# A change to a kernel

A Trainium2 kernel in raw Bass. Each change is traced through the code before it is run; then its result is given, and at the end why.

## The inputs

From the reference program:

~~~python
kernel_name = 'mk_metaformer_d1_conv_nhwc128_2ec4f1'
~~~

The reference program's inputs, by name, type and shape:

~~~text
x: float32 [4, 32, 128, 128]
L0_conv_key_w: float32 [1, 16, 16, 9, 2]
L0_conv_key_skip_w: float32 [1, 16]
L0_conv_key_skip_b: float32 [16]
L0_conv_query_w: float32 [1, 16, 16, 9, 2]
L0_conv_query_skip_w: float32 [1, 16]
L0_conv_query_skip_b: float32 [16]
L0_conv_value_w: float32 [1, 16, 16, 9, 2]
L0_conv_value_skip_w: float32 [1, 16]
L0_conv_value_skip_b: float32 [16]
L0_conv_proj_w: float32 [16, 1, 32, 17, 2]
L0_conv_proj_skip_w: float32 [16, 1]
L0_conv_proj_skip_b: float32 [1]
L0_conv_norm1_g: float32 [1]
L0_conv_norm1_b: float32 [1]
L0_conv_attn_norm_g: float32 [1]
L0_conv_attn_norm_b: float32 [1]
L0_conv_norm2_g: float32 [1]
L0_conv_norm2_b: float32 [1]
L0_conv_mixer_w1: float32 [1, 1, 32, 17, 2]
L0_conv_mixer_skip_w1: float32 [1, 1]
L0_conv_mixer_skip_b1: float32 [1]
L0_conv_mixer_norm_g1: float32 [1]
L0_conv_mixer_norm_b1: float32 [1]
L0_conv_mixer_w2: float32 [1, 1, 32, 17, 2]
L0_conv_mixer_skip_w2: float32 [1, 1]
L0_conv_mixer_skip_b2: float32 [1]
L0_conv_mixer_norm_g2: float32 [1]
L0_conv_mixer_norm_b2: float32 [1]
L0_conv_mixer_out_g: float32 [1]
L0_conv_mixer_out_b: float32 [1]
L0_ffn_W: float32 [128, 128]
L0_ffn_V: float32 [128, 128]
L0_ffn_gamma: float32 [128]
L0_ffn_beta: float32 [128]
~~~

## The kernel

This version passes the check below. Parts that the changes do not touch are left out, as marked.

~~~python
from contextlib import ExitStack
import numpy as np
import concourse.bass as bass
from concourse import mybir
F32 = mybir.dt.float32
I32 = mybir.dt.int32
ALU = mybir.AluOpType
ACT = mybir.ActivationFunctionType
AX = mybir.AxisListType
NT, H, W = 128, 128, 128
NB, TB = 4, 32
NH, HG = 16, 4
MH, MW = 32, 16
MODES = MW * 2 * MH
LH, LW = 16, 8
NF = 65
PIX = H * W
LN_C_EPS, EPS = 1e-6, 1e-5
XC = 8
XR = H // XC
LN_DVE, LN_POOL = 4, 6
G4 = NT // 4
P2_T = 12
P2_MOVE = 128
LN2_ACT = (4, 3)
LAG_P2, LAG_M2 = 5, 7
MIX_RING = 5
PROD_DVE, PROD_POOL = 32, 20
LAG_LN, LAG_TR, LAG_MV, LAG_W, LAG_WX, LAG_BN = 6, 7, 8, 9, 10, 12
STEPS, BURN = 16, 8
GUESS = 0.5
Q = H // STEPS
CHUNKS = TB * Q
GR = NB
TOL = 1e-5
FUNCS = [("c", 0), ("c", 32)] + [("c", k) for k in range(1, 32)] + [("s", k) for k in range(1, 33)]
COS = {k: i for i, (f, k) in enumerate(FUNCS) if f == "c"}
SIN = {k: i for i, (f, k) in enumerate(FUNCS) if f == "s"}
SCALARS = ["norm1_g", "attn_norm_g", "attn_norm_b", "norm2_g", "norm2_b", "mixer_norm_g1",
           "mixer_norm_b1", "mixer_norm_g2", "mixer_out_g", "mixer_out_b", "mixer_skip_w1",
           "mixer_skip_b1", "mixer_skip_w2"]
ROW_AT = {n: (i, 1) for i, n in enumerate(SCALARS)}
for _i, _n in enumerate(["query_skip_w", "key_skip_w", "value_skip_w", "proj_skip_w"]):
    ROW_AT[_n] = (len(SCALARS) + NH * _i, NH)
ROW_W = len(SCALARS) + 4 * NH
ROW_AT["mixer_w1"] = (ROW_W, MH * 17 * 2)
ROW_AT["mixer_w2"] = (ROW_W + MH * 17 * 2, MH * 17 * 2)
ROW_N = ROW_W + 2 * MH * 17 * 2
def constants():
    n = np.arange(128)
    def func(f, k):
        a = 2 * np.pi * n * k / 128
        return np.cos(a) if f == "c" else np.sin(a)
# ... lines 54 to 89 left out
CONST, CONST_AT = constants()
def metaformer(nc, t, out):
# ... lines 92 to 95 left out
    with ctx:
        def sb(name, shape, dt=F32):
            return ctx.enter_context(nc.sbuf_tensor(name, shape, dt))
        def sem(name):
            return ctx.enter_context(nc.semaphore(name))
        PS = ctx.enter_context(nc.psum_tensor("PS", [128, 8, 512], F32))
        CST = sb("CST", [128, CONST.shape[1]])
        def const(name):
            a, n = CONST_AT[name]
            return CST[:, a:a + n]
        ident, basis, gram_fn, edge_fn = const("ident"), const("basis"), const("gram"), const("edge")
        row_modes, col_modes, basis17 = const("row_modes"), const("col_modes"), const("basis17")
        def const_on(name, n):
            a = CONST_AT[name][0]
            return CST[:, a:a + n]
# ... lines 111 to 113 left out
        BIG2 = sb("BIG2", [128, PIX])
        BIG3 = sb("BIG3", [128, PIX])
        SML = sb("SML", [128, 2624])
        FLAG = sb("FLAG", [1, 1], I32)
        def flat(a):
            n = 1
            for k in a.shape:
                n *= k
            names = "abcde"[:len(a.shape)]
            v = a.rearrange(" ".join(names) + " -> (" + " ".join(names) + ")") if len(names) > 1 else a
            return v.unsqueeze(0)
# ... lines 125 to 127 left out
        x_w = BIG2[:, :].rearrange("w (h t) -> w h t", t=NT)
        a0 = BIG2[:, :].rearrange("h (t w) -> h t w", w=W)
        rx = BIG2[:, 0:4096].rearrange("f (j t) -> f j t", t=NT)
        u_re = BIG2[:, 4096:6144].rearrange("m (n t) -> m n t", t=NT)
        u_im = BIG2[:, 6144:8192].rearrange("m (n t) -> m n t", t=NT)
        u_p = BIG2[:, 8192:10240].rearrange("m (n t) -> m n t", t=NT)
        u_q = BIG2[:, 10240:12288].rearrange("m (n t) -> m n t", t=NT)
        wr = BIG2[:, 12288:16384].rearrange("p (g w v h) -> p g w v h", g=4, v=2, h=MH)
        row_var = BIG3[:, 2816:2944]
        vr = BIG3[:, 2944:3072]
        p1 = BIG3[:, 0:NF * NT].rearrange("h (f t) -> h f t", t=NT)
        wcp = BIG3[0:NH, 8320:8320 + 1088 + 3 * 288 + 2]
        w_proj = wcp[:, 0:1088].rearrange("n (h w v) -> n h w v", h=MH, v=2)
        w_val = wcp[:, 1088:1376].rearrange("n (h w v) -> n h w v", h=LH, v=2)
        w_key = wcp[:, 1376:1664].rearrange("n (h w v) -> n h w v", h=LH, v=2)
        w_qry = wcp[:, 1664:1952].rearrange("n (h w v) -> n h w v", h=LH, v=2)
        wy = BIG3[0:NH, 10276:11300].rearrange("n (w v h) -> n w v h", v=2, h=MH)
        wtmp = BIG3[0:NH, 11300:11812].rearrange("n (w h) -> n w h", h=MH)
        aqk = BIG3[:, 12352:12416].rearrange("m (k n) -> m k n", n=NH)
        mqk = BIG3[:, 12320:12352].rearrange("m (k n) -> m k n", n=NH)
        wqk = BIG3[:, 12288:12304]
        qk_c = BIG3[0:NH, 7600:8112].rearrange("n (k w h) -> n k w h", k=4, h=LH)
        mqt = BIG3[:, 11940:11956]
        xlow = BIG3[:, 11300:11556].rearrange("t (v w h) -> t v w h", v=2, w=LW)
        xlow_t = BIG3[:, 11556:11812].rearrange("m (v t) -> m v t", v=2)
        edge_t = BIG3[0:64, 11812:11940]
        pswv = BIG3[:, 12304:12320]
        PRM = BIG3[:, 12544:12544 + ROW_N]
        gf = BIG3[:, 12416:12544]
        row_sum = BIG3[:, 14800:15312].rearrange("w (k t) -> w k t", t=NT)
        edge_x = BIG3[:, 11956:12212].rearrange("w (k t) -> w k t", t=NT)
        t0 = BIG3[:, 14800:15824]
        prob_t = BIG3[:, 15824:16336].rearrange("p (g t) -> p g t", g=4)
        scr = BIG3[:, 0:512].rearrange("t (n s) -> t n s", s=TB)
# ... lines 162 to 168 left out
        g_c = BIG3[:, 2080:2112]
        smax = BIG3[:, 2112:2128]
        ssum = BIG3[:, 2128:2144]
        cx = BIG3[:, 2144:3168]
        sq_dump = BIG3[:, 0:1024]
        xrep = BIG3[:, 4096:8192].rearrange("p (b w v h) -> p b w v h", b=4, v=2, h=MH)
        def prod(n):
            hg, b = n // 4, n % 4
            v = BIG2[:, 4096 + 2048 * b:6144 + 2048 * b] if hg % 2 else (
                BIG2[:, 2048 * b:2048 * b + 2048] if b < 2 else BIG3[:, 4096 + 2048 * b:6144 + 2048 * b])
            return v.rearrange("p (a w v h) -> p a w v h", a=2, v=2, h=MH)
        x_mix = BIG3[:, 5632:5632 + 512 * MIX_RING].rearrange("t (k w h) -> t k w h", k=MIX_RING, h=H)
        zt = BIG3[0:64, 0:4096].rearrange("k (t p) -> k t p", p=32)
        ta1 = BIG3[:, 4096:8192].rearrange("k (g n) -> k g n", n=H)
        y_m = BIG3[:, 8192:9216]
        ma = BIG3[:, 9216:10240]
# ... lines 185 to 196 left out
        def wx(g):
            v = BIG3[:, :].rearrange("d (b h t) -> d b h t", b=NB, t=TB)
            return v[:, 4 * g // TB, :, 4 * g % TB:4 * g % TB + 4]
        ts = SML[:, 0:1024]
        ln_w = SML[:, 0:1024].rearrange("w (k n) -> w k n", k=2)
        start_a = SML[:, 0:1024].rearrange("d (q t) -> d q t", q=Q)
        start_b = SML[:, 1600:2624].rearrange("d (q t) -> d q t", q=Q)
# ... lines 204 to 220 left out
        def s(name):
            if name not in scn:
                scn[name] = len(scn)
                assert len(scn) <= 54
            return sc[:, scn[name]:scn[name] + 1]
        def prm(name):
            a, n = ROW_AT[name]
            return PRM[:, a:a + n]
        def modes(a):
            return a.rearrange("t (w v h) -> t w v h", v=2, h=MH)
        z3_1 = BIG3[:, 4096:5632].rearrange("t (w k h) -> t w k h", k=3, h=MH)
        z3_2 = BIG3[:, 9216:10752].rearrange("t (w k h) -> t w k h", k=3, h=MH)
        wy_rows = nc.dram_tensor("wy_rows", [NH, MODES], F32).ap()
        sems = {}
        def S(name):
            if name not in sems:
                sems[name] = sem(name)
            return sems[name]
        def bank(k):
            return PS[:, k, :]
        cx_ps = PS[:, 0:2, :].rearrange("t a n -> t (a n)")
        y_ps = PS[:, 2:4, :].rearrange("t a n -> t (a n)")
        modes_ps = PS[:, 4:6, :].rearrange("t a n -> t (a n)")
# ... lines 244 to 247 left out
        def four(x, n):
            u, j = n // 2, n % 2
            return x[:, 8 * u:8 * u + 8, :].rearrange("h (a j t) w -> h a j (t w)", a=2, j=2)[:, :, j, :]
        def four_at(n):
            t = 8 * (n // 2) + 2 * (n % 2)
            return [t, t + 1, t + 4, t + 5]
        def halves(k):
            return bank(k).rearrange("h (a x) -> h a x", a=2)
        def emptied(e, name, n):
            if (n + 1) // 2:
                e.wait_ge(S(name + "_act"), (n + 1) // 2)
            if n // 2:
                e.wait_ge(S(name + "_dve"), n // 2)
        def empty(e, name, n0, n1, move):
            act = e is scalar_engine
            for n in range(n0, n1):
                if (n % 2 == 0) == act:
                    e.wait_ge(S(name + "_filled"), n + 1)
                    move(e, n).then_inc(S(name + ("_act" if act else "_dve")), 1)
        def copy(e, o, i):
            return e.activation(o, i, ACT.Copy) if e is scalar_engine else e.tensor_copy(o, i)
        def move_col(e, n):
            return copy(e, x_w[:, 4 * n:4 * n + 4, :].rearrange("w h t -> w (h t)"), bank(n % 4))
        def move_p1(e, n):
            k = P1_N[n]
            return copy(e, p1[:, :, 7 * n:7 * n + k],
                        PS[:, n % 4, 0:NF * k].rearrange("h (t f) -> h f t", f=NF))
        def move_rx(e, n):
            return copy(e, rx[:, 4 * n:4 * n + 4, :].rearrange("f j t -> f (j t)"), bank(n % 4))
        def move_zt(base):
            return lambda e, n: copy(e, zt[:, :, 4 * n:4 * n + 4],
                                     PS[0:64, base + n % 4, :].rearrange("k (p t) -> k t p", p=4))
        def move_ta(ta, base):
            return lambda e, n: copy(e, ta[:, 4 * n:4 * n + 4, :].rearrange("k g n -> k (g n)"),
                                     bank(base + n % 4))
        def move_p2(e, n):
            k = P2_N[n]
            return copy(e, p2[:, :, P2_T * n:P2_T * n + k],
                        PS[:, 6 + n % 2, 0:33 * k].rearrange("w (t f) -> w f t", f=33))
        def move_lnw(e, n):
            return copy(e, ln_w[:, n % 2].rearrange("w (h t) -> w t h", t=4),
                        bank(n % 2).rearrange("w (t h) -> w t h", t=4))
        def at(states, g, j):
            return states[:, :, bass.ds(j, 1), TB * g:TB * g + TB]
        def start(g):
            return start_a[:, :, TB * g:TB * g + TB].unsqueeze(2)
        def sums(g, dj):
            return PS[:, g + GR * dj, 0:Q * TB].rearrange("d (q j t) -> d q j t", q=Q, t=TB)
# ... lines 296 to 316 left out
        def _(sp):
            sp.dma_start(ident, t["const"][:, 0:128]).then_inc(S("ident_in"), 16)
            for c in range(XC):
                rows = slice(XR * c, XR * c + XR)
                sp.dma_start(x_t[:, rows, :], x_tok[:, rows, :]).then_inc(S(f"x_in{c}"), 16)
            sp.dma_start(CST[:, 128:], t["const"][:, 128:]).then_inc(S("const_in"), 16)
            for name, (a, n) in ROW_AT.items():
                sp.dma_start(PRM[:, a:a + n], flat(t[name]).to_broadcast([128, n])).then_inc(S("prm"), 16)
            sp.dma_start(wcp[:, 0:1088], t["proj_w"].rearrange("n o h w v -> n (o h w v)")).then_inc(S("w_in"), 16)
            for name, a in (("value_w", 1088), ("key_w", 1376), ("query_w", 1664)):
                sp.dma_start(wcp[:, a:a + 288], t[name].rearrange("o n h w v -> n (o h w v)")).then_inc(S("w_in"), 16)
            sp.dma_start(wcp[:, 1952:1953], t["value_skip_w"].rearrange("o n -> n o")).then_inc(S("w_in"), 16)
            sp.dma_start(wcp[:, 1953:1954], t["proj_skip_w"]).then_inc(S("w_in"), 16)
            sp.dma_start(w_t, t["W"]).then_inc(S("w_in"), 16)
            sp.dma_start(v_t, t["V"]).then_inc(S("w_in"), 16)
            sp.dma_start(s("gamma"), t["gamma"].unsqueeze(1)).then_inc(S("w_in"), 16)
            sp.dma_start(s("beta"), t["beta"].unsqueeze(1)).then_inc(S("w_in"), 16)
            sp.wait_ge(S("wy"), 4)
            sp.dma_start(wy_rows, wy.rearrange("n w v h -> n (w v h)")).then_inc(S("wy_out"), 16)
            sp.wait_ge(S("wy_out"), 16)
            sp.wait_ge(S("p1_filled"), len(P1_N))
            sp.wait_ge(S("edge_x"), 1)
            for hg in range(NH // HG):
                for n in range(HG):
                    sp.dma_start(wr[TB * n:TB * n + TB, hg].rearrange("s w v h -> s (w v h)"),
                                 wy_rows[HG * hg + n:HG * hg + n + 1, :].to_broadcast([TB, MODES])).then_inc(S("rep"), 16)
            sp.wait_ge(S("ts"), 1)
            sp.wait_ge(S("rx_filled"), 8)
            for b in range(NB):
                for n in range(HG):
                    sp.dma_start(xrep[TB * n:TB * n + TB, b].rearrange("s w v h -> s (w v h)"),
                                 ts[TB * b:TB * b + TB, :]).then_inc(S("rep"), 16)
            sp.wait_ge(S("y_filled"), 1)
            for g in range(G4):
                if g >= 3:
                    sp.wait_ge(S("xa"), g - 2)
                sp.dma_start(stage[:, g % 3, :, :],
                             x_row[:, 4 * g:4 * g + 4, :]).then_inc(S(f"stage_in{g % 3}"), 16)
            for g in range(G4):
                sp.wait_ge(S("result"), g + 1)
                sp.dma_start(out_row[:, 4 * g:4 * g + 4, :],
                             a0[:, 4 * g:4 * g + 4, :]).then_inc(S("stored"), 16)
            sp.wait_ge(S("stored"), 16 * G4)
        SMALL_IN = 10
        @block.gpsimd
        def _(pool):
            seq = [0]
            def link(ins):
                seq[0] += 1
                ins.then_inc(S("pool_seq"), 1)
                pool.wait_ge(S("pool_seq"), seq[0])
# ... lines 368 to 378 left out
            last.then_inc(S("qk_c"), 1)
            def b(part, lo=None, w=MW):
                v = w_proj[:, :, 1:1 + w, part] if lo is None else w_proj[:, lo, 1:1 + w, part]
                return v.rearrange("n h w -> n w h")
            def a(part, k):
                return w_val[:, 8 * k:8 * k + 8, 1:9, part].rearrange("n h w -> n w h")
            for part in range(2):
                link(pool.tensor_scalar(wy[:, :, part, :], b(part), wv, None, ALU.mult))
            for k, lo in enumerate(lows):
                tk = wtmp[:, 0:LW, 8 * k:8 * k + 8]
                for part, (p, q, op) in ((0, (0, 0, ALU.add)), (0, (1, 1, ALU.subtract)),
                                      (1, (0, 1, ALU.add)), (1, (1, 0, ALU.add))):
                    o = wy[:, 0:LW, part, lo]
                    link(pool.tensor_tensor(tk, b(p, lo, LW), a(q, k), ALU.mult))
                    link(pool.tensor_tensor(o, o, tk, op))
                for part in range(2):
                    o = wy[:, 0:LW, part, lo]
                    link(pool.tensor_scalar(tk, a(part, k), ps, None, ALU.mult))
                    pool.tensor_tensor(o, o, tk, ALU.add).then_inc(S("wy"), 1)
                    pool.wait_ge(S("wy"), 2 * k + part + 1)
            pool.wait_ge(S("m_low"), 1)
            mb = mqk[:, 1, :].unsqueeze(2).to_broadcast([128, NH, NT])
            xb = [xlow_t[:, k, :].unsqueeze(1).to_broadcast([128, NH, NT]) for k in range(2)]
            pool.tensor_tensor(u_p, mb, xb[1], ALU.mult).then_inc(S("u_prod"), 1)
            pool.tensor_tensor(u_q, mb, xb[0], ALU.mult).then_inc(S("u_prod"), 1)
            for hg in range(NH // HG):
                if hg == 0:
                    pool.wait_ge(S("rep"), 16 * 32)
                    pool.wait_ge(S("g_filled"), 1)
                    pool.wait_ge(S("s_filled"), 1)
                if hg >= 2:
                    pool.wait_ge(S("prod_used"), hg - 1)
                pool.tensor_tensor(prod(4 * hg + 3)[:, 0, :, 1, :], xrep[:, 3, :, 1, :], wr[:, hg, :, 0, :],
                                   ALU.mult).then_inc(S("prod_pool"), 1)
                for b in range(NB):
                    pool.tensor_tensor(prod(4 * hg + b)[:, 1, :, 1, :], xrep[:, b, :, 0, :], wr[:, hg, :, 1, :],
                                       ALU.mult).then_inc(S("prod_pool"), 1)
            pool.wait_ge(S("prod_dve"), PROD_DVE)
            pool.wait_ge(S("prod_pool"), PROD_POOL)
            for g in range(32):
                if g >= MIX_RING:
# ... lines 420 to 455 left out
        def _(pe):
            def mm(o, l, rhs, start=True, stop=True, **k):
                return pe.matmul(o, l, rhs, start=start, stop=stop, **k)
            def tr(o, i):
                n = i.partition_size() if callable(i.partition_size) else i.partition_size
                return pe.matmul(o, i, ident[0:n, 0:n], is_transpose=True, start=True, stop=True)
            def gram(n):
                emptied(pe, "col", n + 1)
                for h in range(4 * n, 4 * n + 4):
                    last = mm(PS[:, 7, 0:128], x_w[:, h, :], x_w[:, h, :], h == 0, h == H - 1)
                return last
# ... lines 467 to 507 left out
            for j in range(8):
                if j >= 4:
                    emptied(pe, "rx", j - 3)
                for half in range(2):
                    o = PS[64 * half:64 * half + 64, j % 4, :]
                    f = 32 * half + 4 * j
                    last = mm(o, gram_fn, p1[:, f:f + 4, :])
                last.then_inc(S("rx_filled"), 1)
                if j == 4:
                    pe.wait_ge(S("xlow"), 1)
                    tr(PS[:, 4, 0:128], xlow[:, 0, :, :])
                    tr(PS[:, 4, 128:256], xlow[:, 1, :, :]).then_inc(S("xlow_filled"), 1)
            emptied(pe, "rx", 8)
            pe.wait_ge(S("gf"), 1)
            for j in range(32):
                mm(PS[:, 7, 0:128], rx[:, j, :], rx[:, j, :], j == 0, False)
            pe.wait_ge(S("edge_t"), 1)
            mm(PS[:, 7, 0:128], edge_t, edge_t, False, True).then_inc(S("g_filled"), 1)
            pe.wait_ge(S("g_s"), 1)
            tr(PS[:, 6, 384:512], g_s).then_inc(S("g_t_filled"), 1)
            pe.wait_ge(S("u"), 1)
            for part, u in enumerate((u_re, u_im)):
                for b in range(NB):
                    tb = slice(TB * b, TB * b + TB)
                    last = mm(PS[tb, 5, :], xlow_t[:, part, tb], u[:, :, tb], part == 0, part == 1,
                              skip_group_check=True)
            last.then_inc(S("s_filled"), 1)
            def attend(hg):
                for a in range(2):
                    pe.wait_ge(S("prod_dve"), 8 * hg + 4 * a + 4)
                    pe.wait_ge(S("prod_pool"), 5 * hg + 4 * a + 1)
                    for k in range(2):
                        for b in range(NB):
                            tb = slice(TB * b, TB * b + TB)
                            rhs = prod(4 * hg + b)[:, a, 8 * k:8 * k + 8, :, :].rearrange("p w v h -> p (w v h)")
                            last = mm(PS[tb, 2 + k, :], prob_t[:, hg, tb], rhs, hg == 0 and a == 0,
                                      hg == 3 and a == 1, skip_group_check=True)
                return last
# ... lines 546 to 549 left out
            pe.wait_ge(S("prob_t"), 1)
            attend(0).then_inc(S("prod_used"), 1)
            pe.wait_ge(S("cbd"), 1)
            tr(PS[:, 6, 0:128], cbd).then_inc(S("c_filled"), 1)
            attend(1).then_inc(S("prod_used"), 1)
            pe.wait_ge(S("cft"), 1)
            tr(PS[:, 6, 128:256], cft)
# ... lines 557 to 565 left out
            def transposes(i, z3, n, zb):
                if n % 4 == 0:
                    pe.wait_ge(S(f"z3_{i}"), n // 4 + 1)
                for p in range(4 * n, 4 * n + 4):
                    part, w = p // 16, p % 16
                    last = tr(PS[0:64, zb + n % 4, 128 * (p % 4):128 * (p % 4) + 128], z3[:, w, 1 - part:3 - part, :])
                last.then_inc(S(f"zt{i}_filled"), 1)
            def rows(i, ta, tb):
                for n in range(8):
                    if n >= 4:
                        emptied(pe, f"ta{i}", n - 3)
                    for g in range(4 * n, 4 * n + 4):
                        last = mm(PS[:, tb + n % 4, 128 * (g % 4):128 * (g % 4) + 128],
                                  zt[:, 4 * g:4 * g + 4, :], fr[0:64, :])
                    last.then_inc(S(f"ta{i}_filled"), 1)
# ... lines 581 to 602 left out
            def pair(u, ta, banks, filled):
                for a in range(2):
                    for j in range(2):
                        rows = slice(64 * j, 64 * j + 64)
                        last = mm(PS[:, banks[j], 256 * a:256 * a + 256], ta[rows, 2 * u + a, :],
                                  block_w[rows, 256 * j:256 * j + 256])
                        if a:
                            last.then_inc(S(filled), 1)
# ... lines 611 to 640 left out
            def skip_factors(n):
                if n == 4:
                    pe.wait_ge(S("dg2"), 1)
                    mm(PS[:, 3, 128:256], ones, dg)
                    pe.wait_ge(S("z0"), 1)
                    tr(PS[0:64, 3, 256:384], z0).then_inc(S("z0t_filled"), 1)
                if n == 7:
                    pe.wait_ge(S("z0t"), 1)
                    mm(PS[:, 3, 384:512], fr[0:64, :], z0t).then_inc(S("g0_filled"), 1)
# ... lines 650 to 694 left out
            def judge(p):
                pe.wait_ge(S("gap"), 1)
                tr(PS[0:1, 0, 0:128], s("gap")).then_inc(S("gap_filled"), 1)
# ... lines 698 to 706 left out
        def _(act):
            def load_table(function):
                act.activation(sc[0:1, 59:60], ident[0:1, 0:1], function)
            roots = [0]
            def root(o, i):
                roots[0] += 1
                act.wait_ge(S("root_of"), roots[0])
                act.activation(o, i, ACT.Sqrt).then_inc(S("root"), 1)
# ... lines 715 to 726 left out
            act.activation(w_t, PS[:, 5, 0:128], ACT.Copy)
            act.activation(v_t, PS[:, 5, 128:256], ACT.Copy).then_inc(S("wt"), 1)
            root(s("s1"), s("rt"))
            act.wait_ge(S("s1"), 1)
            empty(act, "p1", 0, len(P1_N), move_p1)
            act.wait_ge(S("t0"), 1)
            act.activation(ts, modes_ps, ACT.Copy, scale=s("s1")).then_inc(S("ts"), 1)
            empty(act, "rx", 0, 8, move_rx)
            load_table(ACT.Exp)
            act.wait_ge(S("s_shift"), 1)
            act.activation(prob, scr, ACT.Exp).then_inc(S("s_exp"), 1)
            act.wait_ge(S("pt_filled"), 1)
            act.activation(prob_t.rearrange("p g t -> p (g t)"), bank(4), ACT.Copy).then_inc(S("prob_t"), 1)
            load_table(ACT.Sqrt)
            act.wait_ge(S("cx_filled"), 1)
            act.activation(cx, cx_ps, ACT.Copy).then_inc(S("cx"), 1)
            act.wait_ge(S("cx"), 1)
            act.activation(sq_dump, cx, ACT.Square, accum_out=s("p_cx")).then_inc(S("p_cx"), 1)
            act.wait_ge(S("ma"), 1)
            act.activation(ztmp, ma, ACT.Square, accum_out=s("p_ma")).then_inc(S("p_ma"), 1)
            root(s("al"), s("rt"))
            root(s("rm"), s("rt"))
# ... lines 749 to 822 left out
        def _(dve):
            seq = [0]
            def link(ins):
                seq[0] += 1
                ins.then_inc(S("dve_seq"), 1)
                dve.wait_ge(S("dve_seq"), seq[0])
            TT, TS, STT = dve.tensor_tensor, dve.tensor_scalar, dve.scalar_tensor_tensor
            roots = [0]
            def ask_root(i, eps):
                TS(s("rt"), i, eps, None, ALU.add).then_inc(S("root_of"), 1)
            def inv_root(o, i, eps, times=None):
                ask_root(i, eps)
                take_root(o, times)
            def take_root(o, times=None):
                roots[0] += 1
                dve.wait_ge(S("root"), roots[0])
                link(dve.reciprocal(o, o))
                if times is not None:
                    link(TT(o, o, times, ALU.mult))
            def ln_rows(c, src, rows):
                for row in rows:
                    last = dve.bn_stats(ln_st[:, c % 2, row, :], src[:, XR * c + row, :])
                return last
            def ln_moments(c, src, rows, eps, keep):
                st = ln_st[:, c % 2]
                link(ln_rows(c, src, rows))
                d, m, dd, v = ln_tmp[:, 4, :], ln_tmp[:, 2 + c % 2, :], ln_tmp[:, 5, :], ln_tmp[:, 6, :]
                TT(m, st[:, :, 1], st[:, :, 4], ALU.add)
                TT(v, st[:, :, 2], st[:, :, 5], ALU.add)
                link(TT(d, st[:, :, 1], st[:, :, 4], ALU.subtract))
                TS(v, v, 1.0 / W, None, ALU.mult)
                link(STT(dd, d, 0.25, d, ALU.mult, ALU.mult))
                keep = keep[:, XR * c:XR * c + XR] if keep is not None else d
                link(TT(keep, dd, v, ALU.add))
                TS(ln_tmp[:, c % 2, :], keep, eps, None, ALU.add).then_inc(S("root_of"), 1)
            def ln_coefs(c, done):
                roots[0] += 1
                dve.wait_ge(S("root"), roots[0])
                rs, b = ln_r[:, XR * c:XR * c + XR], ln_b[:, XR * c:XR * c + XR]
                link(dve.reciprocal(rs, rs))
                STT(b, ln_tmp[:, 2 + c % 2, :], -0.5, rs, ALU.mult, ALU.mult).then_inc(S(done), 1)
                dve.wait_ge(S(done), c + 1)
# ... lines 865 to 884 left out
            dve.wait_ge(S("gf_filled"), 1)
            dve.tensor_copy(gf, PS[:, 7, 0:NT]).then_inc(S("gf"), 1)
            dve.wait_ge(S("wt"), 1)
            wq, wk = prm("query_skip_w"), prm("key_skip_w")
# ... lines 889 to 895 left out
                link(TT(mqk[:, part, :], mqk[:, part, :], mqt, op))
            link(TT(mqk[:, 0, :], mqk[:, 0, :], wqk, ALU.subtract))
            link(TS(mqk[:, :, :], mqk[:, :, :], 128.0, None, ALU.mult))
            emptied(dve, "col", 32)
            for k in range(8):
                empty(dve, "p1", 2 * k, 2 * k + 2, move_p1)
                half = slice(64 * (k % 2), 64 * (k % 2) + 64)
# ... lines 903 to 905 left out
            TT(edge_x[:, 0, :], row_sum[:, 0, :], row_sum[:, 2, :], ALU.subtract)
            TT(edge_x[:, 1, :], row_sum[:, 1, :], row_sum[:, 3, :], ALU.subtract).then_inc(S("edge_x"), 1)
            empty(dve, "p1", 16, len(P1_N), move_p1)
            dve.wait_ge(S("modes_filled"), 1)
            dve.tensor_copy(t0, modes_ps).then_inc(S("t0"), 1)
            dve.wait_ge(S("ts"), 1)
            dve.wait_ge(S("wy"), 4)
            tsm = modes(ts)
            for k, lo in enumerate((slice(0, 8), slice(24, 32))):
                last = dve.tensor_copy(xlow[:, :, :, 8 * k:8 * k + 8],
                                       tsm[:, 0:LW, :, lo].rearrange("t w v h -> t v w h"))
            last.then_inc(S("xlow"), 1)
            empty(dve, "rx", 0, 4, move_rx)
            dve.wait_ge(S("xlow_filled"), 1)
            dve.tensor_copy(xlow_t.rearrange("m v t -> m (v t)"), PS[:, 4, 0:256]).then_inc(S("m_low"), 1)
            empty(dve, "rx", 4, 8, move_rx)
            dve.wait_ge(S("edge_t_filled"), 1)
            dve.tensor_copy(edge_t, PS[0:64, 6, 256:384]).then_inc(S("edge_t"), 1)
            dve.wait_ge(S("m_low"), 1)
            mb = mqk[:, 0, :].unsqueeze(2).to_broadcast([128, NH, NT])
            xb = [xlow_t[:, k, :].unsqueeze(1).to_broadcast([128, NH, NT]) for k in range(2)]
            TT(u_re, mb, xb[0], ALU.mult)
            link(TT(u_im, mb, xb[1], ALU.mult))
            dve.wait_ge(S("g_filled"), 1)
            TS(g_s, PS[:, 7, 0:NT], s("s1"), None, ALU.mult).then_inc(S("g_s"), 1)
            dve.wait_ge(S("u_prod"), 1)
            TT(u_re, u_re, u_p, ALU.subtract)
            dve.wait_ge(S("u_prod"), 2)
            TT(u_im, u_im, u_q, ALU.add).then_inc(S("u"), 1)
            dve.wait_ge(S("g_t_filled"), 1)
            dve.memset(cbd, 0.0)
            for b in range(NB):
# ... lines 938 to 941 left out
            link(TT(stmp, wqk.unsqueeze(2).to_broadcast([128, NH, TB]),
                    g_c.unsqueeze(1).to_broadcast([128, NH, TB]), ALU.mult))
            dve.wait_ge(S("s_filled"), 1)
            link(TT(scr, stmp, PS[:, 5, :].rearrange("t (n s) -> t n s", s=TB), ALU.add))
            link(dve.tensor_reduce(smax, scr, AX.X, ALU.max))
            TT(scr, scr, smax.unsqueeze(2).to_broadcast([128, NH, TB]), ALU.subtract).then_inc(S("s_shift"), 1)
            def product_re(hg, b):
                n = 1 if b == 3 else 2
                TT(prod(4 * hg + b)[:, 0, :, 0:n], xrep[:, b, :, 0:n],
                   wr[:, hg, :, 0:1, :].to_broadcast([128, MW, n, MH]), ALU.mult).then_inc(S("prod_dve"), 1)
            dve.wait_ge(S("rep"), 16 * 32)
            product_re(0, 0)
            dve.wait_ge(S("s_exp"), 1)
            link(dve.tensor_reduce(ssum, prob, AX.X, ALU.add))
            link(dve.reciprocal(ssum, ssum))
            TT(prob, prob, ssum.unsqueeze(2).to_broadcast([128, NH, TB]), ALU.mult).then_inc(S("prob"), 1)
            dve.wait_ge(S("prob"), 1)
            def products(hg, b0=0):
                if hg >= 2:
                    dve.wait_ge(S("prod_used"), hg - 1)
                for b in range(b0, NB):
                    product_re(hg, b)
                for b in range(NB):
                    STT(prod(4 * hg + b)[:, 1, :, 0, :], xrep[:, b, :, 1, :], -1.0, wr[:, hg, :, 1, :],
                        ALU.mult, ALU.mult).then_inc(S("prod_dve"), 1)
            products(0, 1)
            link(TT(stmp, prob, pswv.unsqueeze(2).to_broadcast([128, NH, TB]), ALU.mult))
            link(dve.tensor_reduce(c32, stmp.rearrange("t n s -> t s n"), AX.X, ALU.add))
# ... lines 970 to 974 left out
            dve.wait_ge(S("c_filled"), 1)
            STT(cft, PS[:, 6, 0:NT], s("s1"), ident, ALU.mult, ALU.add).then_inc(S("cft"), 1)
            dve.wait_ge(S("k1_filled"), 1)
            link(dve.tensor_copy(cf, PS[:, 6, 128:256]))
# ... lines 979 to 1144 left out
            def add_z(b, dj, j):
                STT(sums(b, dj), wx_step[:, b, :, bass.ds(j, 1), :], s("bs"), sums(b, dj),
                    ALU.mult, ALU.add).then_inc(S("vy_wx"), 1)
            def sweep(n, k0, j0):
                for dj in range(0 if j0 == 0 else 1, 2):
                    for g in range(GR):
                        dve.wait_ge(S("vy"), GR * (k0 + dj - 1) + g + 1)
                        add_z(g, dj, j0 + dj)
                with dve.Fori(1, (STEPS - j0) // 2) as i:
                    for dj in range(2):
                        for g in range(GR):
                            dve.wait_ge(S("vy"), i * (2 * GR) + (GR * (k0 + dj - 1) + g + 1))
                            add_z(g, dj, i * 2 + (j0 + dj))
            def starts(k):
                for g in range(GR):
                    dve.wait_ge(S("state"), k * GR + (g + 1 - GR))
                    a, b = TB * g, TB * g + TB
                    last = y_s[:, :, STEPS - 1, a:b]
                    dve.tensor_copy(start_a[:, 1:Q, a:b], last[:, 0:Q - 1, :])
                    dve.tensor_copy(start_a[:, 0, a + 1:b], last[:, Q - 1, 0:TB - 1]).then_inc(S("start"), 1)
# ... lines 1165 to 1186 left out
_NAMES = ["x", "L0_conv_key_w", "L0_conv_key_skip_w", "L0_conv_query_w", "L0_conv_query_skip_w",
# ... lines 1188 to 1193 left out
def kernel(**inputs):
# ... lines 1195 to 1198 left out
    for name in _NAMES + ["const"]:
        a = np.ascontiguousarray(CONST if name == "const" else inputs[name])
        arrays[f"in_{name}"] = a
        tensors[name.replace("L0_conv_", "").replace("L0_ffn_", "")] = nc.dram_tensor(
            f"in_{name}", a.shape, mybir.dt.from_np(a.dtype), kind="ExternalInput").ap()
    out = nc.dram_tensor("out_x", inputs["x"].shape, F32, kind="ExternalOutput").ap()
# ... lines 1205 to 1208 left out
~~~

## The check

Each version is built for the chip and then run in the instruction-level simulator with its race detector on. The run must end, and the outputs must be finite and agree with the reference within bounds. A version can fail by a data race, a semaphore race, a deadlock, NaN or inf, wrong values, a read of memory that it has not written, or a refusal by the build. The simulator fills memory that was never written with NaN and refuses most reads of bytes that still belong to an earlier tile.

## Change 1, to the kernel above

~~~diff
--- before.py
+++ after.py
@@ -25,7 +25,9 @@
 LN2_ACT = (4, 3)
 LAG_P2, LAG_M2 = 5, 7
 MIX_RING = 5
-PROD_DVE, PROD_POOL = 32, 20
+POOL_B = [(3, 4)] * 4
+PROD_POOL = sum(b - a for a, b in POOL_B)
+PROD_DVE = NH - PROD_POOL
 LAG_LN, LAG_TR, LAG_MV, LAG_W, LAG_WX, LAG_BN = 6, 7, 8, 9, 10, 12
 STEPS, BURN = 16, 8
 GUESS = 0.5
@@ -128,11 +130,11 @@
         x_w = BIG2[:, :].rearrange("w (h t) -> w h t", t=NT)
         a0 = BIG2[:, :].rearrange("h (t w) -> h t w", w=W)
         rx = BIG2[:, 0:4096].rearrange("f (j t) -> f j t", t=NT)
-        u_re = BIG2[:, 4096:6144].rearrange("m (n t) -> m n t", t=NT)
-        u_im = BIG2[:, 6144:8192].rearrange("m (n t) -> m n t", t=NT)
-        u_p = BIG2[:, 8192:10240].rearrange("m (n t) -> m n t", t=NT)
-        u_q = BIG2[:, 10240:12288].rearrange("m (n t) -> m n t", t=NT)
-        wr = BIG2[:, 12288:16384].rearrange("p (g w v h) -> p g w v h", g=4, v=2, h=MH)
+        u_rr = BIG2[:, 4096:6144].rearrange("m (n t) -> m n t", t=NT)
+        u_ri = BIG2[:, 6144:8192].rearrange("m (n t) -> m n t", t=NT)
+        u_ir = BIG2[:, 8192:10240].rearrange("m (n t) -> m n t", t=NT)
+        u_ii = BIG3[:, 2144:4192].rearrange("m (n t) -> m n t", t=NT)
+        wr = BIG2[:, 10240:16384].rearrange("p (g w k h) -> p g w k h", g=4, k=3, h=MH)
         row_var = BIG3[:, 2816:2944]
         vr = BIG3[:, 2944:3072]
         p1 = BIG3[:, 0:NF * NT].rearrange("h (f t) -> h f t", t=NT)
@@ -141,21 +143,22 @@
         w_val = wcp[:, 1088:1376].rearrange("n (h w v) -> n h w v", h=LH, v=2)
         w_key = wcp[:, 1376:1664].rearrange("n (h w v) -> n h w v", h=LH, v=2)
         w_qry = wcp[:, 1664:1952].rearrange("n (h w v) -> n h w v", h=LH, v=2)
-        wy = BIG3[0:NH, 10276:11300].rearrange("n (w v h) -> n w v h", v=2, h=MH)
-        wtmp = BIG3[0:NH, 11300:11812].rearrange("n (w h) -> n w h", h=MH)
+        wy = BIG3[0:NH, 10276:11812].rearrange("n (w k h) -> n w k h", k=3, h=MH)
+        wtmp = BIG3[0:NH, 15824:16336].rearrange("n (w h) -> n w h", h=MH)
         aqk = BIG3[:, 12352:12416].rearrange("m (k n) -> m k n", n=NH)
         mqk = BIG3[:, 12320:12352].rearrange("m (k n) -> m k n", n=NH)
         wqk = BIG3[:, 12288:12304]
         qk_c = BIG3[0:NH, 7600:8112].rearrange("n (k w h) -> n k w h", k=4, h=LH)
         mqt = BIG3[:, 11940:11956]
-        xlow = BIG3[:, 11300:11556].rearrange("t (v w h) -> t v w h", v=2, w=LW)
-        xlow_t = BIG3[:, 11556:11812].rearrange("m (v t) -> m v t", v=2)
-        edge_t = BIG3[0:64, 11812:11940]
+        mqn = BIG3[:, 11956:11972]
+        xlow = SML[:, 0:256].rearrange("t (v w h) -> t v w h", v=2, w=LW)
+        xlow_t = SML[:, 256:512].rearrange("m (v t) -> m v t", v=2)
+        edge_t = SML[0:64, 512:640]
         pswv = BIG3[:, 12304:12320]
         PRM = BIG3[:, 12544:12544 + ROW_N]
         gf = BIG3[:, 12416:12544]
         row_sum = BIG3[:, 14800:15312].rearrange("w (k t) -> w k t", t=NT)
-        edge_x = BIG3[:, 11956:12212].rearrange("w (k t) -> w k t", t=NT)
+        edge_x = BIG3[:, 11972:12228].rearrange("w (k t) -> w k t", t=NT)
         t0 = BIG3[:, 14800:15824]
         prob_t = BIG3[:, 15824:16336].rearrange("p (g t) -> p g t", g=4)
         scr = BIG3[:, 0:512].rearrange("t (n s) -> t n s", s=TB)
@@ -169,14 +172,13 @@
         g_c = BIG3[:, 2080:2112]
         smax = BIG3[:, 2112:2128]
         ssum = BIG3[:, 2128:2144]
-        cx = BIG3[:, 2144:3168]
+        cx = BIG3[:, 14800:15824]
         sq_dump = BIG3[:, 0:1024]
-        xrep = BIG3[:, 4096:8192].rearrange("p (b w v h) -> p b w v h", b=4, v=2, h=MH)
+        xrep = BIG3[:, 4192:10336].rearrange("p (b w k h) -> p b w k h", b=4, k=3, h=MH)
+        PROD_AT = [(BIG2, 0), (BIG2, 1536), (BIG3, 10336), (BIG3, 2144)] + [(BIG2, 4096 + 1536 * b) for b in range(4)]
         def prod(n):
-            hg, b = n // 4, n % 4
-            v = BIG2[:, 4096 + 2048 * b:6144 + 2048 * b] if hg % 2 else (
-                BIG2[:, 2048 * b:2048 * b + 2048] if b < 2 else BIG3[:, 4096 + 2048 * b:6144 + 2048 * b])
-            return v.rearrange("p (a w v h) -> p a w v h", a=2, v=2, h=MH)
+            tile, a = PROD_AT[n % 8]
+            return tile[:, a:a + 1536].rearrange("p (w k h) -> p w k h", k=3, h=MH)
         x_mix = BIG3[:, 5632:5632 + 512 * MIX_RING].rearrange("t (k w h) -> t k w h", k=MIX_RING, h=H)
         zt = BIG3[0:64, 0:4096].rearrange("k (t p) -> k t p", p=32)
         ta1 = BIG3[:, 4096:8192].rearrange("k (g n) -> k g n", n=H)
@@ -197,7 +199,7 @@
         def wx(g):
             v = BIG3[:, :].rearrange("d (b h t) -> d b h t", b=NB, t=TB)
             return v[:, 4 * g // TB, :, 4 * g % TB:4 * g % TB + 4]
-        ts = SML[:, 0:1024]
+        ts = BIG3[:, 10336:11872].rearrange("t (w k h) -> t w k h", k=3, h=MH)
         ln_w = SML[:, 0:1024].rearrange("w (k n) -> w k n", k=2)
         start_a = SML[:, 0:1024].rearrange("d (q t) -> d q t", q=Q)
         start_b = SML[:, 1600:2624].rearrange("d (q t) -> d q t", q=Q)
@@ -230,7 +232,7 @@
             return a.rearrange("t (w v h) -> t w v h", v=2, h=MH)
         z3_1 = BIG3[:, 4096:5632].rearrange("t (w k h) -> t w k h", k=3, h=MH)
         z3_2 = BIG3[:, 9216:10752].rearrange("t (w k h) -> t w k h", k=3, h=MH)
-        wy_rows = nc.dram_tensor("wy_rows", [NH, MODES], F32).ap()
+        wy_rows = nc.dram_tensor("wy_rows", [NH, 3 * MW * MH], F32).ap()
         sems = {}
         def S(name):
             if name not in sems:
@@ -331,22 +333,22 @@
             sp.dma_start(v_t, t["V"]).then_inc(S("w_in"), 16)
             sp.dma_start(s("gamma"), t["gamma"].unsqueeze(1)).then_inc(S("w_in"), 16)
             sp.dma_start(s("beta"), t["beta"].unsqueeze(1)).then_inc(S("w_in"), 16)
-            sp.wait_ge(S("wy"), 4)
-            sp.dma_start(wy_rows, wy.rearrange("n w v h -> n (w v h)")).then_inc(S("wy_out"), 16)
+            sp.wait_ge(S("wy3"), 2)
+            sp.dma_start(wy_rows, wy.rearrange("n w k h -> n (w k h)")).then_inc(S("wy_out"), 16)
             sp.wait_ge(S("wy_out"), 16)
             sp.wait_ge(S("p1_filled"), len(P1_N))
             sp.wait_ge(S("edge_x"), 1)
             for hg in range(NH // HG):
                 for n in range(HG):
-                    sp.dma_start(wr[TB * n:TB * n + TB, hg].rearrange("s w v h -> s (w v h)"),
-                                 wy_rows[HG * hg + n:HG * hg + n + 1, :].to_broadcast([TB, MODES])).then_inc(S("rep"), 16)
-            sp.wait_ge(S("ts"), 1)
+                    sp.dma_start(wr[TB * n:TB * n + TB, hg].rearrange("s w k h -> s (w k h)"),
+                                 wy_rows[HG * hg + n:HG * hg + n + 1, :].to_broadcast([TB, 3 * MW * MH])).then_inc(S("rep"), 16)
+            sp.wait_ge(S("ts"), 3)
             sp.wait_ge(S("rx_filled"), 8)
             for b in range(NB):
                 for n in range(HG):
-                    sp.dma_start(xrep[TB * n:TB * n + TB, b].rearrange("s w v h -> s (w v h)"),
-                                 ts[TB * b:TB * b + TB, :]).then_inc(S("rep"), 16)
-            sp.wait_ge(S("y_filled"), 1)
+                    sp.dma_start(xrep[TB * n:TB * n + TB, b].rearrange("s w k h -> s (w k h)"),
+                                 ts[TB * b:TB * b + TB].rearrange("t w k h -> t (w k h)")).then_inc(S("rep"), 16)
+            sp.wait_ge(S("ma"), 1)
             for g in range(G4):
                 if g >= 3:
                     sp.wait_ge(S("xa"), g - 2)
@@ -383,36 +385,34 @@
             def a(part, k):
                 return w_val[:, 8 * k:8 * k + 8, 1:9, part].rearrange("n h w -> n w h")
             for part in range(2):
-                link(pool.tensor_scalar(wy[:, :, part, :], b(part), wv, None, ALU.mult))
+                link(pool.tensor_scalar(wy[:, :, 1 + part, :], b(part), wv, None, ALU.mult))
             for k, lo in enumerate(lows):
                 tk = wtmp[:, 0:LW, 8 * k:8 * k + 8]
                 for part, (p, q, op) in ((0, (0, 0, ALU.add)), (0, (1, 1, ALU.subtract)),
                                       (1, (0, 1, ALU.add)), (1, (1, 0, ALU.add))):
-                    o = wy[:, 0:LW, part, lo]
+                    o = wy[:, 0:LW, 1 + part, lo]
                     link(pool.tensor_tensor(tk, b(p, lo, LW), a(q, k), ALU.mult))
                     link(pool.tensor_tensor(o, o, tk, op))
                 for part in range(2):
-                    o = wy[:, 0:LW, part, lo]
+                    o = wy[:, 0:LW, 1 + part, lo]
                     link(pool.tensor_scalar(tk, a(part, k), ps, None, ALU.mult))
                     pool.tensor_tensor(o, o, tk, ALU.add).then_inc(S("wy"), 1)
                     pool.wait_ge(S("wy"), 2 * k + part + 1)
+            wy_re, wy_im = wy[:, :, 1, :], wy[:, :, 2, :]
+            link(pool.tensor_tensor(wy[:, :, 0, :], wy_re, wy_im, ALU.add))
+            pool.tensor_scalar(wy[:, :, 0, :], wy[:, :, 0, :], -1.0, None, ALU.mult).then_inc(S("wy3"), 1)
+            pool.tensor_tensor(wy_im, wy_im, wy_re, ALU.subtract).then_inc(S("wy3"), 1)
             pool.wait_ge(S("m_low"), 1)
-            mb = mqk[:, 1, :].unsqueeze(2).to_broadcast([128, NH, NT])
-            xb = [xlow_t[:, k, :].unsqueeze(1).to_broadcast([128, NH, NT]) for k in range(2)]
-            pool.tensor_tensor(u_p, mb, xb[1], ALU.mult).then_inc(S("u_prod"), 1)
-            pool.tensor_tensor(u_q, mb, xb[0], ALU.mult).then_inc(S("u_prod"), 1)
+            pool.tensor_tensor(u_ir, mqk[:, 1, :].unsqueeze(2).to_broadcast([128, NH, NT]),
+                               xlow_t[:, 0, :].unsqueeze(1).to_broadcast([128, NH, NT]), ALU.mult).then_inc(S("u_pool"), 1)
+            pool.wait_ge(S("rep"), 16 * 32)
+            pool.wait_ge(S("g_filled"), 1)
+            pool.wait_ge(S("s_filled"), 1)
             for hg in range(NH // HG):
-                if hg == 0:
-                    pool.wait_ge(S("rep"), 16 * 32)
-                    pool.wait_ge(S("g_filled"), 1)
-                    pool.wait_ge(S("s_filled"), 1)
                 if hg >= 2:
                     pool.wait_ge(S("prod_used"), hg - 1)
-                pool.tensor_tensor(prod(4 * hg + 3)[:, 0, :, 1, :], xrep[:, 3, :, 1, :], wr[:, hg, :, 0, :],
-                                   ALU.mult).then_inc(S("prod_pool"), 1)
-                for b in range(NB):
-                    pool.tensor_tensor(prod(4 * hg + b)[:, 1, :, 1, :], xrep[:, b, :, 0, :], wr[:, hg, :, 1, :],
-                                       ALU.mult).then_inc(S("prod_pool"), 1)
+                for b in range(*POOL_B[hg]):
+                    pool.tensor_tensor(prod(4 * hg + b), xrep[:, b], wr[:, hg], ALU.mult).then_inc(S("prod_pool"), 1)
             pool.wait_ge(S("prod_dve"), PROD_DVE)
             pool.wait_ge(S("prod_pool"), PROD_POOL)
             for g in range(32):
@@ -525,21 +525,24 @@
             mm(PS[:, 7, 0:128], edge_t, edge_t, False, True).then_inc(S("g_filled"), 1)
             pe.wait_ge(S("g_s"), 1)
             tr(PS[:, 6, 384:512], g_s).then_inc(S("g_t_filled"), 1)
-            pe.wait_ge(S("u"), 1)
-            for part, u in enumerate((u_re, u_im)):
+            pe.wait_ge(S("u_dve"), 2)
+            pe.wait_ge(S("u_pool"), 1)
+            pe.wait_ge(S("u_act"), 1)
+            for n, (part, u) in enumerate(((0, u_rr), (1, u_ri), (1, u_ir), (0, u_ii))):
                 for b in range(NB):
                     tb = slice(TB * b, TB * b + TB)
-                    last = mm(PS[tb, 5, :], xlow_t[:, part, tb], u[:, :, tb], part == 0, part == 1,
+                    last = mm(PS[tb, 5, :], xlow_t[:, part, tb], u[:, :, tb], n == 0, n == 3,
                               skip_group_check=True)
             last.then_inc(S("s_filled"), 1)
             def attend(hg):
+                pe.wait_ge(S("prod_pool"), sum(b - a for a, b in POOL_B[:hg + 1]))
+                pe.wait_ge(S("prod_dve"), 4 * (hg + 1) - sum(b - a for a, b in POOL_B[:hg + 1]))
                 for a in range(2):
-                    pe.wait_ge(S("prod_dve"), 8 * hg + 4 * a + 4)
-                    pe.wait_ge(S("prod_pool"), 5 * hg + 4 * a + 1)
                     for k in range(2):
                         for b in range(NB):
                             tb = slice(TB * b, TB * b + TB)
-                            rhs = prod(4 * hg + b)[:, a, 8 * k:8 * k + 8, :, :].rearrange("p w v h -> p (w v h)")
+                            v = prod(4 * hg + b)[:, 8 * k:8 * k + 8]
+                            rhs = v[:, :, 0::2, :] if a else v[:, :, 1:2, :].to_broadcast([128, 8, 2, MH])
                             last = mm(PS[tb, 2 + k, :], prob_t[:, hg, tb], rhs, hg == 0 and a == 0,
                                       hg == 3 and a == 1, skip_group_check=True)
                 return last
@@ -730,8 +733,16 @@
             act.wait_ge(S("s1"), 1)
             empty(act, "p1", 0, len(P1_N), move_p1)
             act.wait_ge(S("t0"), 1)
-            act.activation(ts, modes_ps, ACT.Copy, scale=s("s1")).then_inc(S("ts"), 1)
+            act.wait_ge(S("wy_out"), 16)
+            for part in range(2):
+                act.activation(ts[:, :, 2 - 2 * part, :], modes(modes_ps)[:, :, part, :], ACT.Copy,
+                               scale=s("s1")).then_inc(S("ts"), 1)
             empty(act, "rx", 0, 8, move_rx)
+            act.wait_ge(S("m_low"), 1)
+            act.wait_ge(S("rx_filled"), 8)
+            for n in range(NH):
+                last = act.activation(u_ii[:, n, :], xlow_t[:, 1, :], ACT.Copy, scale=mqn[:, n:n + 1])
+            last.then_inc(S("u_act"), 1)
             load_table(ACT.Exp)
             act.wait_ge(S("s_shift"), 1)
             act.activation(prob, scr, ACT.Exp).then_inc(S("s_exp"), 1)
@@ -896,6 +907,7 @@
                 link(TT(mqk[:, part, :], mqk[:, part, :], mqt, op))
             link(TT(mqk[:, 0, :], mqk[:, 0, :], wqk, ALU.subtract))
             link(TS(mqk[:, :, :], mqk[:, :, :], 128.0, None, ALU.mult))
+            link(TS(mqn, mqk[:, 1, :], -1.0, None, ALU.mult))
             emptied(dve, "col", 32)
             for k in range(8):
                 empty(dve, "p1", 2 * k, 2 * k + 2, move_p1)
@@ -908,13 +920,12 @@
             empty(dve, "p1", 16, len(P1_N), move_p1)
             dve.wait_ge(S("modes_filled"), 1)
             dve.tensor_copy(t0, modes_ps).then_inc(S("t0"), 1)
-            dve.wait_ge(S("ts"), 1)
-            dve.wait_ge(S("wy"), 4)
-            tsm = modes(ts)
-            for k, lo in enumerate((slice(0, 8), slice(24, 32))):
-                last = dve.tensor_copy(xlow[:, :, :, 8 * k:8 * k + 8],
-                                       tsm[:, 0:LW, :, lo].rearrange("t w v h -> t v w h"))
+            dve.wait_ge(S("ts"), 2)
+            for part in range(2):
+                for k, lo in enumerate((slice(0, 8), slice(24, 32))):
+                    last = dve.tensor_copy(xlow[:, part, :, 8 * k:8 * k + 8], ts[:, 0:LW, 2 - 2 * part, lo])
             last.then_inc(S("xlow"), 1)
+            TT(ts[:, :, 1, :], ts[:, :, 0, :], ts[:, :, 2, :], ALU.add).then_inc(S("ts"), 1)
             empty(dve, "rx", 0, 4, move_rx)
             dve.wait_ge(S("xlow_filled"), 1)
             dve.tensor_copy(xlow_t.rearrange("m v t -> m (v t)"), PS[:, 4, 0:256]).then_inc(S("m_low"), 1)
@@ -924,14 +935,10 @@
             dve.wait_ge(S("m_low"), 1)
             mb = mqk[:, 0, :].unsqueeze(2).to_broadcast([128, NH, NT])
             xb = [xlow_t[:, k, :].unsqueeze(1).to_broadcast([128, NH, NT]) for k in range(2)]
-            TT(u_re, mb, xb[0], ALU.mult)
-            link(TT(u_im, mb, xb[1], ALU.mult))
+            TT(u_rr, mb, xb[0], ALU.mult).then_inc(S("u_dve"), 1)
+            TT(u_ri, mb, xb[1], ALU.mult).then_inc(S("u_dve"), 1)
             dve.wait_ge(S("g_filled"), 1)
             TS(g_s, PS[:, 7, 0:NT], s("s1"), None, ALU.mult).then_inc(S("g_s"), 1)
-            dve.wait_ge(S("u_prod"), 1)
-            TT(u_re, u_re, u_p, ALU.subtract)
-            dve.wait_ge(S("u_prod"), 2)
-            TT(u_im, u_im, u_q, ALU.add).then_inc(S("u"), 1)
             dve.wait_ge(S("g_t_filled"), 1)
             dve.memset(cbd, 0.0)
             for b in range(NB):
@@ -945,25 +952,18 @@
             link(TT(scr, stmp, PS[:, 5, :].rearrange("t (n s) -> t n s", s=TB), ALU.add))
             link(dve.tensor_reduce(smax, scr, AX.X, ALU.max))
             TT(scr, scr, smax.unsqueeze(2).to_broadcast([128, NH, TB]), ALU.subtract).then_inc(S("s_shift"), 1)
-            def product_re(hg, b):
-                n = 1 if b == 3 else 2
-                TT(prod(4 * hg + b)[:, 0, :, 0:n], xrep[:, b, :, 0:n],
-                   wr[:, hg, :, 0:1, :].to_broadcast([128, MW, n, MH]), ALU.mult).then_inc(S("prod_dve"), 1)
+            def products(hg, b0=0, b1=None):
+                if hg >= 2:
+                    dve.wait_ge(S("prod_used"), hg - 1)
+                for b in range(b0, POOL_B[hg][0] if b1 is None else b1):
+                    TT(prod(4 * hg + b), xrep[:, b], wr[:, hg], ALU.mult).then_inc(S("prod_dve"), 1)
             dve.wait_ge(S("rep"), 16 * 32)
-            product_re(0, 0)
+            products(0, 0, 1)
             dve.wait_ge(S("s_exp"), 1)
             link(dve.tensor_reduce(ssum, prob, AX.X, ALU.add))
             link(dve.reciprocal(ssum, ssum))
             TT(prob, prob, ssum.unsqueeze(2).to_broadcast([128, NH, TB]), ALU.mult).then_inc(S("prob"), 1)
             dve.wait_ge(S("prob"), 1)
-            def products(hg, b0=0):
-                if hg >= 2:
-                    dve.wait_ge(S("prod_used"), hg - 1)
-                for b in range(b0, NB):
-                    product_re(hg, b)
-                for b in range(NB):
-                    STT(prod(4 * hg + b)[:, 1, :, 0, :], xrep[:, b, :, 1, :], -1.0, wr[:, hg, :, 1, :],
-                        ALU.mult, ALU.mult).then_inc(S("prod_dve"), 1)
             products(0, 1)
             link(TT(stmp, prob, pswv.unsqueeze(2).to_broadcast([128, NH, TB]), ALU.mult))
             link(dve.tensor_reduce(c32, stmp.rearrange("t n s -> t s n"), AX.X, ALU.add))
~~~

### Trace

1. Hunks in diff order.
- Constants: `POOL_B = [(3, 4)] * 4`, `PROD_POOL` = 4, `PROD_DVE` = 12.
- BIG2: `u_rr` 4096:6144, `u_ri` 6144:8192, `u_ir` 8192:10240, `wr` 10240:16384. BIG3: `u_ii` 2144:4192.
- `wy` 10276:11812, `wtmp` 15824:16336, new `mqn` 11956:11972, `edge_x` 11972:12228. `xlow`, `xlow_t`, `edge_t` go to SML 0:640.
- `cx` goes to BIG3 14800:15824, `xrep` to 4192:10336, `ts` to 10336:11872; `prod` has eight places of 1536.
- `wy_rows` is [16, 1536]. SP waits on `wy3`, on `ts` 3, and on `ma` instead of `y_filled` before the stage loads.
- Pool makes three planes of `wy` and whole products; PE runs four score groups and new `attend` operands; ACT writes two `ts` planes and `u_ii`; DVE makes `mqn`, the `ts` sum, two `u` products and whole products.

2. Algebra of the products. Weight planes: k0 = -(wr+wi), k1 = wr, k2 = wi-wr. ACT writes `ts[:, :, 2 - 2 * part, :]`: part 0 gives plane 2 = xr, part 1 gives plane 0 = xi; DVE gives plane 1 = xr+xi. Then k1+k0 = (xr+xi)wr - xi(wr+wi) = xr·wr - xi·wi, and k1+k2 = xi·wr + xr·wi. `attend` adds k1 to both v at a=0, and planes `0::2` at a=1, so v=0 gets k0 and v=1 gets k2. Each right side is 8·2·32 = 512 columns in (w, v, h) order. The values are right.

3. Does Pool read planes of `wy` too early? The wait `S("wy") >= 4` precedes. The sum is linked, so it completes before the scale by -1 in plane 0 and before `wy_im - wy_re` overwrites plane 2. The last two instructions touch different outputs. SP waits for `wy3` 2, and both increments come from them. Closed.

4. Is the scores sum the same? Old: u_re = m0·xr - m1·xi, u_im = m0·xi + m1·xr. New groups: part 0 with `u_rr` = m0·xr, part 1 with `u_ri` = m0·xi, part 1 with `u_ir` = m1·xr, part 0 with `u_ii` = (-m1)·xi. Start is at n == 0 in each block `tb`. The Trainium skill's PSUM page says that the first matmul clears the written-bits of the bank in the 32-partition quadrants it writes; each `tb` is one quadrant, so the four blocks do not clear one another.

5. `ts` over `wy` (10336:11812 shared). ACT has `act.wait_ge(S("wy_out"), 16)` before its first write, so the DMA read of `wy` has landed. Can that wait cycle? SP issues the store after `wy3` alone, before `p1_filled`, and Pool reaches `wy3` before it waits for `m_low`. No printed edge leads back to ACT's `ts`.

6. Semaphore `ts`: ACT raises it to 2, DVE waits for 2 and only then raises it to 3, SP waits for 3. No other increment can meet either wait. `xlow` copies have shape [128, 8, 8] on both sides, and `xlow` is raised by the last of four. DVE's dropped `wy` wait guarded `xlow` against the old `wtmp` at 11300; neither is there now.

7. `xrep` 4192:10336 covers p1 up to 8320, `wcp` 8320:10274 and the head of `wy`. SP waits `rx_filled` 8 for p1, and has `wy_out` for `wy` and, through the linked Pool chain, `wcp`. It ends where `ts`, its source, begins. Count: 16 weight plus 16 token DMAs give 512 = 16·32. Closed.

8. `wr` 10240:16384 lies in `x_w`. The DMAs follow `p1_filled` for all of P1 and `edge_x`, the same guards that covered 12288 upward. `u_ir` ends at 10240. No shared column.

9. `u_ii` over p1: ACT waits `m_low` and `rx_filled` 8, so the printed p1 reads are over. `mqn` is linked on DVE long before `m_low`, and is a [128, 1] scale for ACT, legal. The increment sits on the sixteenth activation; ScalarE's queue is strict FIFO, and PE waits `u_act`. Does ACT's wait block `rx`? DVE raises `m_low` after emptying n = 1, 3 and `xlow_filled`, which PE raises at j = 4 without needing ACT's later work. No cycle.

10. Product places. hg 0: b0 BIG2 0:1536, b1 1536:3072 over `rx`; DVE has waited `g_filled`. b2 is 10336:11872 over `ts`; `rep` 512 and DVE's own earlier wait close it. b3 is BIG3 2144:3680 over `u_ii`; Pool waits `s_filled`. hg 1 lies at 4096:10240 over the three other `u` tiles; DVE passed `s_filled` before `s_shift`, and Pool passed it too. hg 2 reuses hg 0 after `prod_used` 1, hg 3 reuses hg 1 after 2.

11. Counts: DVE makes b0 of hg 0, then b1, b2, then three per hg: 3, 6, 9, 12. PE waits 4(hg+1)-(hg+1) = 3, 6, 9, 12, and Pool 1, 2, 3, 4. The final Pool waits are 12 and 4. They match.

12. SML 0:640: `xlow_t` is read by DVE, Pool, ACT and PE, all before `s_filled`. The old `ts` lived in 0:1024 until `rep` 512. Later readers such as `ln_w` lie in omitted code, but nothing printed writes there in between.

13. PSUM: ACT reads banks 4 and 5 after `t0`; PE transposes into bank 4 after `xlow`, which follows both ACT reads through `ts` 2. Bank 5 is written later still. No collision.

14. `cx` over `t0`: is `t0` dead once `cx_filled` is reached? The matmul that makes `cx_ps` is left out; its name and `cft` = C·s1 + identity fit a last read before `cx_filled`. Nothing printed reads `t0` afterwards. `wtmp` at 15824 is used before `prob_t` is written, and `t0` ends at 15824.

15. Stage loads now wait `ma`. The place of `stage` is left out; the wait would protect `cx` if they overlap. ACT's `Square` of `cx` precedes its wait on `ma`, yet whether the increment of `ma` follows `p_cx` is unprinted. That is the one open edge. No printed line shows an unordered pair.

16. Weighing: arithmetic, counts, aliases and waits close in the printed code. The riskiest new access is `ts` written over `wy` and later overwritten by prod 2; `wy_out` 16 and `rep` 512 close it. The residue is `cx` beside `t0` and `stage`; if it failed, it would be a data race. The forecast is a pass.

Verdict before the run: it passes the check (chance of passing: 75 in 100).

### Result

The version passed the check.

## Why change 1 passed

A near version failed with a data race:

~~~text
RaceCondition: Single-core race (core 0)
WRITE(BIG3) without proper synchronization with prior op READ(BIG3) which is PE instruction #441, but this WRITE is only synchronized with PE instructions through #440.
Prior Instruction I-1318 :  PE Matmult wait:S[rx_dve]>=2 out=[dt.float32@PS_set+1536:[[4096, 64], [1, 512]]] in=[dt.float32@BIG3_set+3584:[[16384, 128], [1, 512]], dt.float32@CST_set+193:[[1416, 128], [1, 64]]] start_tensor_calc=True stop_tensor_calc=True tile_size=(128, 64) tile_position=(0, 0) 
[cut]
~~~

From that version to this one:

~~~diff
--- before.py
+++ after.py
@@ -740,4 +740,5 @@
             empty(act, "rx", 0, 8, move_rx)
             act.wait_ge(S("m_low"), 1)
+            act.wait_ge(S("rx_filled"), 8)
             for n in range(NH):
                 last = act.activation(u_ii[:, n, :], xlow_t[:, 1, :], ACT.Copy, scale=mqn[:, n:n + 1])
~~~

The easiest place to break is `u_ii` at BIG3 2144:4192, which reuses `p1` columns that PE is still reading. For `j` = 7, `half` = 0, f is 28, so the matmul reads columns 3584:4096. ACT's `u_ii[:, n, :]` writes from n = 11 (3552:3680) onward overlap them.

ACT's other waits fall one fill short. Its last `empty` for rx, n = 6, waits for `rx_filled` 7. `m_low` needs only `xlow_filled`, raised at `j == 4`, and DVE's copies n = 1 and 3. The added `act.wait_ge(S("rx_filled"), 8)` covers `j` = 7, because the increment sits on its second half.

The near version lacks only that line. Its message names a PE read at `BIG3_set+3584`, 512 columns wide, into `PS_set+1536` (bank 3), with `wait:S[rx_dve]>=2`. That is `j` = 7, first half, with `emptied(pe, "rx", 4)`. "Only synchronized with PE instructions through #440" fits the end of `j` = 6. The part of the message shown does not name the write, but the one line that removes the fault stands directly before ACT's `u_ii` activations, and no other printed write reaches columns 3584:4096 between the `p1` fills and `rx_filled` 8. The deciding rule comes from the message and code: an overwrite by another engine needs a wait that covers the last earlier read.

The trace in hindsight. Step 9 decided it: it quotes both ACT waits, `m_low` and `rx_filled` 8, and closes `u_ii` over `p1`. It did not show that 7 fills would be too few, which the near run shows. Recounted: `xrep` ends at 10336, products reach 12 and 4, `rep` is 512. Steps 14 and 15 rested partly on left-out lines: the reader of `t0`, the place of `stage`, and where `ma` is raised. Step 14's argument from the name `cft` was a guess. The pass settles for the checker that these opened no reported race; on the chip it settles nothing (not run).

To carry over. When a new tile is laid over a buffer that a matmul loop reads, find the last trip that reads the shared columns and check that the writer waits for that trip's count; copying out every other bank may cover only the trip before it.
